# A change to a kernel

A Trainium2 kernel in Tile for eight cores. Each change is traced through the code before it is run; then its result is given, and at the end why.

## The inputs

From the reference program:

~~~python
kernel_name = 'mk_flamingo_gated_d1_seqx_r8_caec54'
~~~

The reference program's inputs, by name, type and shape, before any split over the cores:

~~~text
x: bfloat16 [4, 256, 256]
ctx_1024: bfloat16 [4, 256, 128]
fside_BxSx2_0: bfloat16 [4, 256, 2]
g_xattn: bfloat16 [1]
g_ffn: bfloat16 [1]
L0_xattn_Wq: bfloat16 [256, 256]
L0_xattn_Wkv: bfloat16 [128, 512]
L0_xattn_Wout: bfloat16 [256, 256]
L0_xattn_bout: bfloat16 [256]
L0_ffn_router_weight: bfloat16 [64, 256]
L0_ffn_gate_up_proj: bfloat16 [64, 256, 192]
L0_ffn_down_proj: bfloat16 [64, 96, 256]
~~~

## The kernel

This version passes the check below.

~~~python
import numpy as np
from contextlib import ExitStack
import concourse.bass as bass
import concourse.tile as tile
from concourse import mybir
BF16 = mybir.dt.bfloat16
F16 = mybir.dt.float16
F32 = mybir.dt.float32
ALU = mybir.AluOpType
ACTF = mybir.ActivationFunctionType
PSUM = bass.MemoryType.PSUM
N_CORES = 8
GROUPS = [list(range(N_CORES))]
E, I, D = 64, 96, 256
CAP = 128.0
SHIFT = -3.0
TWO_PI = float(2 * np.pi) * (1 - 2e-7)
MAGIC = 12582912.0
def input_shard_spec():
    return {
        "x": (("core_a", "core_b"), "hbm", None),
        "ctx_1024": (("core_a", "core_b"), None, None),
        "fside_BxSx2_0": (("core_a", "core_b"), None, None),
    }
def _consts():
    upper = np.triu(np.ones((128, 128), np.float16), 1)
    hmask = ((np.arange(128)[:, None] // 8) % 4 == np.arange(4)[None, :]).astype(np.float16)
    p, c = np.arange(128)[:, None], np.arange(8)[None, :]
    after = ((p > c) & (p < 8)).astype(np.float16)
    own = (p == c).astype(np.float16)
    return np.concatenate([upper, np.repeat(hmask, 128, axis=1), after, own], axis=1)
def kernel(tc: tile.TileContext, ins: dict, outs: list) -> None:
    nc = tc.nc
    out = outs[0]
    x, ctx, pos = ins["x"], ins["ctx_1024"], ins["fside_BxSx2_0"]
    wq, wkv = ins["L0_xattn_Wq"], ins["L0_xattn_Wkv"]
    wout, bout = ins["L0_xattn_Wout"], ins["L0_xattn_bout"]
    rw, gu, dn = ins["L0_ffn_router_weight"], ins["L0_ffn_gate_up_proj"], ins["L0_ffn_down_proj"]
    V, A, G = nc.vector, nc.scalar, nc.gpsimd
    with ExitStack() as st:
        st.enter_context(tc.manual_schedule(engines={mybir.EngineType.Activation, mybir.EngineType.DVE, mybir.EngineType.PE}))
        cp = st.enter_context(tc.tile_pool(name="const", bufs=1))
        wk = st.enter_context(tc.tile_pool(name="work", bufs=1))
        pt = st.enter_context(tc.tile_pool(name="ps_t", bufs=2, space=PSUM))
        po = st.enter_context(tc.tile_pool(name="ps_o", bufs=1, space=PSUM))
        pos_sb = cp.tile([128, 2, 2], BF16, name="pos_sb")
        nc.sync.dma_start(out=pos_sb[:], in_=pos[0, :, :].rearrange("(k p) c -> p k c", p=128))
        x_sb = cp.tile([128, D], BF16, name="x_sb")
        nc.sync.dma_start(out=x_sb[:], in_=x[0, :, :])
        ctx_sb = cp.tile([128, 2, 128], BF16, name="ctx_sb")
        nc.sync.dma_start(out=ctx_sb[:], in_=ctx[0, :, :].rearrange("(k p) c -> p k c", p=128))
        wkv_sb = cp.tile([128, 512], BF16, name="wkv_sb")
        nc.sync.dma_start(out=wkv_sb[:], in_=wkv[:, :])
        wq_sb = cp.tile([128, 2, D], BF16, name="wq_sb")
        nc.sync.dma_start(out=wq_sb[:], in_=wq[:, :].rearrange("(p j) c -> p j c", j=2))
        cst = cp.tile([128, 656], F16, name="cst")
        cdram = nc.inline_tensor(_consts(), name="kconst")
        nc.sync.dma_start(out=cst[:], in_=cdram[:, :])
        gts = cp.tile([128, 2], BF16, name="gts")
        nc.sync.dma_start(out=gts[:, 0:1], in_=ins["g_xattn"][:].unsqueeze(0).to_broadcast([128, 1]))
        nc.sync.dma_start(out=gts[:, 1:2], in_=ins["g_ffn"][:].unsqueeze(0).to_broadcast([128, 1]))
        wo_sb = cp.tile([128, 2, D + 1], BF16, name="wo_sb")
        rw_sb = cp.tile([64, D], BF16, name="rw_sb")
        bo_sb = cp.tile([1, D + 1], BF16, name="bo_sb")
        gu_sb, dn_sb = [], []
        for c in range(16):
            es = slice(4 * c, 4 * c + 4)
            g_ = cp.tile([128, 4, 2, 192], BF16, name=f"gu{c}")
            nc.sync.dma_start(out=g_[:], in_=gu[es, :, :].rearrange("e (p j) f -> p e j f", j=2))
            gu_sb.append(g_)
            if c == 0:
                nc.sync.dma_start(out=wo_sb[:, :, 0:D], in_=wout[:, :].rearrange("(j p) c -> p j c", p=128))
                nc.sync.dma_start(out=rw_sb[:], in_=rw[:, :])
                nc.sync.dma_start(out=bo_sb[:, 0:D], in_=bout[:].unsqueeze(0))
        dnv = dn[:, :, :].rearrange("e i h -> (e i) h").rearrange("(b p) h -> p b h", p=128)
        held = []
        for c in range(24):
            d_ = cp.tile([128, 2, D], BF16, name=f"dn{c}")
            ld = nc.sync.dma_start(out=d_[:], in_=dnv[:, 2 * c:2 * c + 2, :])
            dn_sb.append(d_)
            if c >= 4:
                held.append(ld)
        upper = cst[:, 0:128]
        hm_full = cst[:, 128:640].rearrange("p (h q) -> p h q", h=4)
        A.preload_act_table_set("silu_and_others")
        zt = cp.tile([128, 256], BF16, name="zt")
        V.memset(zt[:], 0.0)
        QB = cp.tile([128, 2, 16, 128], F16, name="QB")
        V.memset(QB[:, 0], 0.0)
        V.memset(QB[:, 1, 0:11], 0.0)
        pid_v = nc.snap(nc.vector.partition_id())
        idb = cp.tile([128, 128], BF16, name="idb")
        G.memset(idb[:], 1.0)
        G.affine_select(out=idb[:], in_=idb[:], pattern=[[-1, 128]], compare_op=ALU.is_equal, fill=0.0, base=0, channel_multiplier=1)
        idh = cp.tile([128, 128], F16, name="idh")
        G.tensor_copy(idh[:], idb[:])
        ident = idh[:]
        eps = cp.tile([128, 1], F32, name="eps")
        G.memset(eps[:], 1e-5)
        shift = cp.tile([128, 1], F32, name="shift")
        G.memset(shift[:], SHIFT)
        vaug = cp.tile([128, 2, 32, 9], F16, name="vaug")
        G.memset(vaug[:], 1.0)
        ones = cp.tile([128, 128], F16, name="ones")
        G.memset(ones[:], 1.0)
        G.memset(QB[:, 1, 11:16], 0.0)
        ps = ExitStack()
        pbig = ps.enter_context(tc.tile_pool(name="ps_s", bufs=2, space=PSUM))
        wz = pbig.tile([128, 224], F32, name="wz", tag="s")
        def warm(n, wz=wz):
            for _ in range(n):
                nc.tensor.matmul(wz[:], lhsT=zt[:, 0:128], rhs=zt[:, 0:224], start=True, stop=True)
        warm(16)
        ang = wk.tile([128, 2, 2, 2, 2, 2], F32, name="ang")
        pb = pos_sb[:].unsqueeze(3).to_broadcast([128, 2, 2, 2])
        for h_, fr in ((0, 1.0), (1, 0.01)):
            V.tensor_scalar(ang[:, :, 0, :, h_], pb, fr / (2 * np.pi), 0.0, ALU.mult, ALU.add)
            V.tensor_scalar(ang[:, :, 1, :, h_], pb, fr / (2 * np.pi), 0.25, ALU.mult, ALU.add)
        angf = ang[:].rearrange("a b c d e f -> a (b c d e f)")
        kk = wk.tile([128, 32], F32, name="kk")
        V.tensor_scalar(kk[:], angf, MAGIC, MAGIC, ALU.add, ALU.subtract)
        V.tensor_tensor(kk[:], angf, kk[:], ALU.subtract)
        sc = wk.tile([128, 2, 2, 8], F16, name="sc")
        A.activation(sc[:].rearrange("a b c d -> a (b c d)"), kk[:], ACTF.Sin, scale=TWO_PI)
        A.preload_act_table_set("natural_log_exp_and_others")
        def stats(src, nm):
            stt = wk.tile([128, 6], F32, name=f"st_{nm}")
            V.bn_stats(stt[:], src)
            mv = wk.tile([128, 2], F32, name=f"mv_{nm}")
            V.bn_aggr(mv[:], stt[:])
            return mv
        def rstd(mv, nm):
            rs = wk.tile([128, 1], F32, name=f"rs_{nm}")
            lv = wk.tile([128, 1], F32, name=f"lv_{nm}")
            A.activation(lv[:], mv[:, 1:2], ACTF.Ln, bias=eps[:])
            A.activation(rs[:], lv[:], ACTF.Exp, scale=-0.5)
            return rs
        mv1 = stats(x_sb[:], "1")
        xc = wk.tile([128, D], F16, name="xc")
        V.tensor_scalar(xc[:], x_sb[:], mv1[:, 0:1], None, ALU.subtract)
        rs1 = rstd(mv1, "1")
        scx = wk.tile([128, 3, 2, 16, 8], F16, name="scx")
        V.tensor_copy(
            scx[:, 0:2].rearrange("p t s h d -> p (t s) h d"),
            sc[:].rearrange("p t s d -> p (t s) d").unsqueeze(2).to_broadcast([128, 4, 16, 8]))
        pu = ps.enter_context(tc.tile_pool(name="ps_u", bufs=1, space=PSUM))
        cT_ps = pt.tile([128, 2, 128], BF16, name="cT_ps", tag="t")
        for k in range(2):
            nc.tensor.transpose(cT_ps[:, k, :], ctx_sb[:, k, :], idb[:])
        warm(2)
        cT = cp.tile([128, 256], BF16, name="cT")
        V.tensor_copy(cT[:], cT_ps[:].rearrange("p k c -> p (k c)"))
        xT_ps = pt.tile([128, 2, 128], F16, name="xT_ps", tag="t")
        xcv = xc[:].rearrange("t (p j) -> t p j", j=2)
        for j in range(2):
            nc.tensor.transpose(xT_ps[:, j, :], xcv[:, :, j], ident)
        warm(1)
        xT = wk.tile([128, 2, 128], F16, name="xT")
        V.tensor_copy(xT[:], xT_ps[:])
        wkr = cp.tile([128, D], BF16, name="wkr")
        wk5 = wkv_sb[:, 0:D].rearrange("p (c r) -> p c r", r=2)
        wkr5 = wkr[:].rearrange("p (c r) -> p c r", r=2)
        V.tensor_scalar(wkr5[:, :, 0], wk5[:, :, 1], -1.0, None, ALU.mult)
        V.tensor_copy(wkr5[:, :, 1], wk5[:, :, 0])
        scf = sc[:].rearrange("p t s d -> p t (s d)")
        V.tensor_scalar(scx[:, 2], scf[:, bass.ds(pid_v % 2, 1), :].rearrange("p t (s d) -> p (t s) d", d=8).unsqueeze(2).to_broadcast([128, 2, 16, 8]), rs1[:], None, ALU.mult)
        rp = cp.tile([128, 3, 2, 128], F16, name="rp")
        rpk_ps = pu.tile([128, 2, 2, 128], F16, name="rpk_ps", tag="u")
        for t in range(2):
            for s in range(2):
                nc.tensor.transpose(rpk_ps[:, t, s, :], scx[:, t, s].rearrange("p h d -> p (h d)"), ident)
        V.tensor_copy(rp[:, 0:2], rpk_ps[:])
        warm(3)
        wol = cp.tile([128, 2, 1], BF16, name="wol")
        bol = cp.tile([1, 1], BF16, name="bol")
        kT = cp.tile([128, 2, 2, 128], F16, name="kT")
        qT = wk.tile([128, 2, 128], F16, name="qT")
        def k_mm(m):
            kps = pt.tile([128, 2, 2, 128], F32, name="kps", tag="t")
            for r_, w_ in ((0, wkv_sb), (1, wkr)):
                nc.tensor.matmul(kps[:, r_].rearrange("p t q -> p (t q)"), lhsT=w_[:, m * 128:(m + 1) * 128], rhs=cT[:], start=True, stop=True)
            return kps
        def k_rope(m, kps):
            ka = wk.tile([128, 2, 128], F32, name="ka", tag="ka", bufs=2)
            kb = wk.tile([128, 2, 128], F32, name="kb", tag="kb", bufs=2)
            V.tensor_tensor(ka[:], kps[:, 0], rp[:, 0:2, 1, :], ALU.mult)
            V.tensor_tensor(kb[:], kps[:, 1], rp[:, 0:2, 0, :], ALU.mult)
            V.tensor_tensor(kT[:, m], ka[:], kb[:], ALU.add)
        def q_mm(m):
            qps = pt.tile([128, 2, 128], F32, name="qps", tag="t")
            for r_, w_ in ((0, wq_sb), (1, wqr)):
                for j in range(2):
                    nc.tensor.matmul(qps[:, r_, :], lhsT=w_[:, j, m * 128:(m + 1) * 128], rhs=xT[:, j, :], start=(j == 0), stop=(j == 1))
            return qps
        def q_rope(m, qps):
            qa = wk.tile([128, 128], F32, name="qa", tag="qa", bufs=2)
            qb = wk.tile([128, 128], F32, name="qb", tag="qb", bufs=2)
            V.tensor_tensor(qa[:], qps[:, 0], rp[:, 2, 1, :], ALU.mult)
            V.tensor_tensor(qb[:], qps[:, 1], rp[:, 2, 0, :], ALU.mult)
            V.tensor_tensor(qT[:, m], qa[:], qb[:], ALU.add)
        def rope0(kps, qps):
            ka, kb = (wk.tile([128, 2, 128], F32, name=n_, tag=n_, bufs=2) for n_ in ("ka", "kb"))
            qa, qb = (wk.tile([128, 128], F32, name=n_, tag=n_, bufs=2) for n_ in ("qa", "qb"))
            V.tensor_tensor(ka[:], kps[:, 0], rp[:, 0:2, 1, :], ALU.mult)
            V.tensor_tensor(kb[:], kps[:, 1], rp[:, 0:2, 0, :], ALU.mult)
            V.tensor_tensor(qa[:], qps[:, 0], rp[:, 2, 1, :], ALU.mult)
            V.tensor_tensor(qb[:], qps[:, 1], rp[:, 2, 0, :], ALU.mult)
            V.tensor_tensor(kT[:, 0], ka[:], kb[:], ALU.add)
            V.tensor_tensor(qT[:, 0], qa[:], qb[:], ALU.add)
        def q_block(m, g):
            gs = slice(32 * g, 32 * g + 32)
            V.tensor_tensor(QB[gs, m, 4 * g:4 * g + 4, :], qT[gs, m:m + 1, :].to_broadcast([32, 4, 128]), hm_full[gs], ALU.mult)
        wqr = cp.tile([128, 2, D], BF16, name="wqr")
        wq5 = wq_sb[:].rearrange("p j (c r) -> p (j c) r", r=2)
        wqr5 = wqr[:].rearrange("p j (c r) -> p (j c) r", r=2)
        G.tensor_scalar(wqr5[:, :, 0], wq5[:, :, 1], -1.0, 0.0, ALU.mult, ALU.add)
        G.tensor_copy(wqr5[:, :, 1], wq5[:, :, 0])
        kps = k_mm(0)
        warm(3)
        rpq_ps = pt.tile([128, 2, 128], F16, name="rpq_ps", tag="t")
        for s in range(2):
            nc.tensor.transpose(rpq_ps[:, s, :], scx[:, 2, s].rearrange("p h d -> p (h d)"), ident)
        A.copy(rp[:, 2], rpq_ps[:])
        warm(2)
        qps = q_mm(0)
        warm(11)
        rope0(kps, qps)
        wom = wk.tile([128, 2, 1], F32, name="wom")
        bom = wk.tile([1, 1], F32, name="bom")
        junk = wk.tile([128, D], BF16, name="junk")
        for j in range(2):
            A.activation(junk[:], wo_sb[:, j, 0:D], ACTF.Copy, scale=1.0 / D, accum_out=wom[:, j, :])
        A.activation(junk[0:1], bo_sb[:, 0:D], ACTF.Copy, scale=1.0 / D, accum_out=bom[:])
        for mean, hi, lo in ((wom[:], wo_sb[:, :, D:D + 1], wol[:]), (bom[:], bo_sb[:, D:D + 1], bol[:])):
            G.tensor_copy(hi, mean)
            G.tensor_tensor(lo, mean, hi, ALU.subtract)
        q_block(0, 0)
        vps = pu.tile([128, 2, 256], F32, name="vps", tag="u")
        for k in range(2):
            nc.tensor.matmul(vps[:, k, :], lhsT=cT[:, k * 128:(k + 1) * 128], rhs=wkv_sb[:, 256:512], start=True, stop=True)
        own = cp.tile([8, 128], F16, name="own")
        after = cp.tile([8, 1], F32, name="after")
        rT = cp.tile([128, 2, 64], BF16, name="rT")
        tg = cp.tile([128, 2], F32, name="tg")
        flag = cp.tile([1, 1], mybir.dt.int32, name="flag")
        def run(safe, ps, pbig, pu):
            ops = [po.tile([128, 16, 9], F32, name="ops0", tag="o")]
            SCALE = float(1.0 / np.sqrt(np.float32(8)))
            rec = wk.tile([128, 32, 1], F32, name="rec")
            a32 = wk.tile([128, 32, 8], F32, name="a32")
            ahl = wk.tile([128, 2, 32, 8], F16, name="ahl")
            aT = wk.tile([128, 2, 2, 128], F16, name="aT")
            def scores_fast(n):
                m, g = divmod(n, 4)
                sps = pbig.tile([128, 2, 512], F32, name="sps", tag="s")
                for kt in range(2):
                    nc.tensor.matmul(sps[:, kt, :], lhsT=kT[:, m, kt, :], rhs=QB[:, m, 4 * g:4 * g + 4].rearrange("p h q -> p (h q)"), start=True, stop=True)
                pT = wk.tile([128, 2, 4, 128], F16, name="pT", tag="pT", bufs=3)
                A.activation(pT[:].rearrange("p k h q -> p k (h q)"), sps[:], ACTF.Exp, scale=SCALE, bias=shift[:])
                return pT
            scores = scores_fast
            def scores_safe(n):
                m, g = divmod(n, 4)
                sps = pbig.tile([128, 2, 512], F32, name="sps", tag="s")
                for kt in range(2):
                    nc.tensor.matmul(sps[:, kt, :], lhsT=kT[:, m, kt, :], rhs=QB[:, m, 4 * g:4 * g + 4].rearrange("p h q -> p (h q)"), start=True, stop=True)
                ss = wk.tile([128, 2, 512], F32, name="ss")
                V.tensor_copy(ss[:], sps[:])
                mx = wk.tile([128, 1, 512], F32, name="mx")
                V.tensor_tensor(mx[:, 0], ss[:, 0], ss[:, 1], ALU.max)
                G.partition_all_reduce(mx[:, 0], mx[:, 0], 128, bass.bass_isa.ReduceOp.max)
                V.tensor_tensor(ss[:], ss[:], mx[:].to_broadcast([128, 2, 512]), ALU.subtract)
                pT = wk.tile([128, 2, 4, 128], F16, name="pT", tag="pT", bufs=3)
                A.activation(pT[:].rearrange("p k h q -> p k (h q)"), ss[:], ACTF.Exp, scale=SCALE)
                return pT
            if safe:
                A.preload_act_table_set("natural_log_exp_and_others")
                scores = scores_safe
            def pv(n, pT):
                for h in range(4):
                    for kt in range(2):
                        nc.tensor.matmul(ops[n // 4][:, 4 * (n % 4) + h, :], lhsT=pT[:, kt, h, :], rhs=vaug[:, kt, 4 * n + h, :], start=(kt == 0), stop=(kt == 1))
            def norm(h0, h1):
                hm, n = slice(h0, h1), h1 - h0
                o_ = ops[h0 // 16][:, h0 % 16:h0 % 16 + n, :]
                V.reciprocal(rec[:, hm], o_[:, :, 8:9])
                V.tensor_tensor(ahl[:, 0, hm], o_[:, :, 0:8], rec[:, hm].to_broadcast([128, n, 8]), ALU.mult)
                V.tensor_tensor(a32[:, hm], o_[:, :, 0:8], rec[:, hm].to_broadcast([128, n, 8]), ALU.mult)
                V.tensor_tensor(ahl[:, 1, hm], a32[:, hm], ahl[:, 0, hm], ALU.subtract)
            def attn_T(m):
                hm = slice(16 * m, 16 * m + 16)
                aT_ps = pt.tile([128, 2, 128], F16, name="aT_ps", tag="t")
                for i_ in range(2):
                    nc.tensor.transpose(aT_ps[:, i_, :], ahl[:, i_, hm].rearrange("t h d -> t (h d)"), ident)
                return aT_ps
            def attn_out(m):
                for i_ in range(2):
                    nc.tensor.matmul(xo_ps[:], lhsT=aT[:, m, i_, :], rhs=wo_sb[:, m, :], start=False, stop=False)
                nc.tensor.matmul(xo_ps[:, D:D + 1], lhsT=aT[:, m, 0, :], rhs=wol[:, m, :], start=False, stop=(m == 1))
            pTs = [scores(0)]
            if not safe:
                q_block(0, 1)
            pTs.append(scores(1))
            if not safe:
                for k in range(2):
                    V.tensor_copy(vaug[:, k, :, 0:8], vps[:, k, :].rearrange("p (h d) -> p h d", d=8))
                q_block(0, 2)
                q_block(0, 3)
                kps = k_mm(1)
                qps = q_mm(1)
                k_rope(1, kps)
                q_rope(1, qps)
                for g in range(4):
                    q_block(1, g)
                V.tensor_copy(own[:], cst[0:8, bass.ds(pid_v + 648, 1)].to_broadcast([8, 128]))
                V.tensor_copy(after[:], cst[0:8, bass.ds(pid_v + 640, 1)])
            ops.append(pu.tile([128, 16, 9], F32, name="ops1", tag="u"))
            for n in range(8):
                if n + 2 < 8:
                    pTs.append(scores(n + 2))
                if n == 2 and not safe:
                    eg = wk.tile([128, 2], F32, name="eg")
                    A.activation(eg[:], gts[:], ACTF.Exp, scale=2.0)
                pv(n, pTs[n])
                if n == 2 and not safe:
                    rT_ps = pt.tile([128, 2, 64], BF16, name="rT_ps", tag="t")
                    rwv = rw_sb[:].rearrange("e (p j) -> e p j", j=2)
                    for j in range(2):
                        nc.tensor.transpose(rT_ps[:, j, :], rwv[:, :, j], idb[0:64, 0:64])
                    V.tensor_copy(rT[:], rT_ps[:])
                if n == 3:
                    norm(0, 16)
                    if not safe:
                        V.tensor_scalar(eg[:], eg[:], 1.0, None, ALU.add)
                        V.reciprocal(eg[:], eg[:])
                        V.tensor_scalar(tg[:], eg[:], -2.0, 1.0, ALU.mult, ALU.add)
                    wz3 = pt.tile([128, 224], F32, name="wz3", tag="t")
                if 4 <= n < 7:
                    warm(3, wz3)
                if n == 5:
                    aT_ps = attn_T(0)
                    V.tensor_copy(aT[:, 0], aT_ps[:])
                if n == 6:
                    norm(16, 28)
                    xo_ps = pbig.tile([128, D + 1], F32, name="xo_ps", tag="s")
                    nc.tensor.matmul(xo_ps[:], lhsT=ones[0:1, :], rhs=bo_sb[:], start=True, stop=False)
                    nc.tensor.matmul(xo_ps[:, D:D + 1], lhsT=ones[0:1, :], rhs=bol[:], start=False, stop=False)
                    attn_out(0)
            wz2 = pbig.tile([128, 224], F32, name="wz2", tag="s")
            warm(6, wz2)
            norm(28, 32)
            aT_ps = attn_T(1)
            V.tensor_copy(aT[:, 1], aT_ps[:])
            warm(4, wz2)
            attn_out(1)
            warm(9, wz2)
            mn2 = wk.tile([128, 1], F32, name="mn2")
            V.scalar_tensor_tensor(mn2[:], xo_ps[:, D:D + 1], tg[:, 0:1], mv1[:, 0:1], ALU.mult, ALU.add)
            x1 = cp.tile([128, D], F32, name="x1")
            V.scalar_tensor_tensor(x1[:], xo_ps[:, 0:D], tg[:, 0:1], x_sb[:], ALU.mult, ALU.add)
            xh = wk.tile([128, D], F16, name="xh")
            V.tensor_scalar(xh[:], x1[:], mn2[:], None, ALU.subtract)
            mv2 = stats(x1[:], "2")
            rs2 = rstd(mv2, "2")
            A.preload_act_table_set("silu_and_others")
            xhT = cp.tile([128, 2, 128], F16, name="xhT")
            xlT = cp.tile([128, 2, 128], F16, name="xlT")
            def tr(src, dst):
                t_ps = pt.tile([128, 2, 128], F16, name="t_ps", tag="t")
                sv = src[:].rearrange("t (p j) -> t p j", j=2)
                for j in range(2):
                    nc.tensor.transpose(t_ps[:, j, :], sv[:, :, j], ident)
                V.tensor_copy(dst[:], t_ps[:])
            tr(xh, xhT)
            warm(2, wz2)
            maskx = wk.tile([128, E + 1], F16, name="maskx")
            mask = maskx[:, 0:E]
            xl = wk.tile([128, D], F16, name="xl")
            V.scalar_tensor_tensor(xl[:], x1[:], mn2[:], xh[:], ALU.subtract, ALU.subtract)
            ps.close()
            pgs = ExitStack()
            pg = pgs.enter_context(tc.tile_pool(name="ps_g", bufs=5, space=PSUM))
            hu, hT = [], []
            def gate_up(c):
                gp = pg.tile([128, 2, 192], F32, name="gp", tag="g")
                for j in range(2):
                    nc.tensor.matmul(gp[:], lhsT=xhT[:, j, :], rhs=gu_sb[c // 2][:, 2 * (c % 2):2 * (c % 2) + 2, j, :], start=(j == 0), stop=(j == 1))
                sg = wk.tile([128, 2, 96], F16, name="sg", tag="sg", bufs=4)
                A.activation(sg[:], gp[:, :, 0:96], ACTF.Silu, scale=rs2[:])
                if c % 2 == 0:
                    hu.append(wk.tile([128, 4, 96], F16, name=f"hu{c // 2}"))
                return gp, sg
            def glu(c, gs_):
                gp, sg = gs_
                i_ = V.tensor_tensor(hu[c // 2][:, 2 * (c % 2):2 * (c % 2) + 2, :], gp[:, :, 96:192], sg[:], ALU.mult)
                if c == 3 and not safe:
                    for ld in held:
                        tc.add_manual_dep(ld.ins, i_.ins.name, mybir.DependencyInfo(mybir.DependencyClass.Sync, mybir.DependencyReason.DATA), reason="counts first")
            hws = {}
            def gate(k):
                h_ = wk.tile([128, 4, 96], F16, name="hw", tag="hw", bufs=4)
                eng = G if k % 3 == 2 else V
                eng.tensor_tensor(h_[:], hu[k][:], wg[:, 4 * k:4 * k + 4].unsqueeze(2).to_broadcast([128, 4, 96]), ALU.mult)
                hws[k] = h_
            def turn(k):
                t_ps = pt.tile([128, 3, 128], F16, name="hT_ps", tag="t")
                hf_ = hws.pop(k)[:].rearrange("p e f -> p (e f)")
                for b in range(3):
                    nc.tensor.transpose(t_ps[:, b, :], hf_[:, 128 * b:128 * b + 128], ident)
                o_ = wk.tile([128, 3, 128], F16, name=f"hT{k}")
                if k % 3 == 2:
                    V.tensor_copy(o_[:], t_ps[:])
                else:
                    A.copy(o_[:], t_ps[:])
                hT.append(o_)
            ys = [po.tile([128, 128], F32, name="y0_ps", tag="o")]
            def down(k, hf):
                cs = slice(128 * hf, 128 * hf + 128)
                for b in range(3):
                    t = 3 * k + b
                    nc.tensor.matmul(ys[hf][:], lhsT=hT[k][:, b, :], rhs=dn_sb[t // 2][:, t % 2, cs], start=(t == 0), stop=(t == 47))
            q = [gate_up(0)]
            tr(xl, xlT)
            q.append(gate_up(1))
            lg_ps = pt.tile([128, E], F32, name="lg_ps", tag="t")
            i_ = 0
            for t_ in (xhT, xlT):
                for j in range(2):
                    nc.tensor.matmul(lg_ps[:], lhsT=t_[:, j, :], rhs=rT[:, j, :], start=(i_ == 0), stop=(i_ == 3))
                    i_ += 1
            bad = wk.tile([128, 32], F32, name="bad")
            nbad = wk.tile([128, 1], F32, name="nbad")
            V.tensor_scalar(bad[:], rec[:, :, 0], 16.0, None, ALU.is_gt)
            V.scalar_tensor_tensor(bad[:], rec[:, :, 0], 1.0 / 60000.0, bad[:], ALU.is_lt, ALU.add, accum_out=nbad[:])
            V.tensor_scalar(maskx[:, E:E + 1], nbad[:], 0.0, None, ALU.is_gt)
            lg = wk.tile([128, E], F32, name="lg")
            V.tensor_copy(lg[:], lg_ps[:])
            top = wk.tile([128, 8], F32, name="top")
            V.max(top[:], lg[:])
            rep = wk.tile([128, E], F32, name="rep")
            V.match_replace(rep[:], top[:], lg[:], -3.0e38)
            V.tensor_tensor(mask, rep[:], lg[:], ALU.not_equal)
            for c in range(2, 5):
                q.append(gate_up(c))
            cn_ps = pt.tile([8, E + 1], F32, name="cn_ps", tag="t")
            nc.tensor.matmul(cn_ps[:], lhsT=ones[:, 0:8], rhs=maskx[:], start=True, stop=True)
            glu(0, q[0])
            glu(1, q[1])
            mine = wk.tile([8, E + 1], F16, name="mine")
            V.tensor_scalar(mine[:, 0:E], cn_ps[:, 0:E], after[:], None, ALU.mult)
            V.tensor_copy(mine[:, E:E + 1], cn_ps[:, E:E + 1])
            every = wk.tile([8, 8, E + 1], F16, name="every")
            with tc.collective(replica_groups=GROUPS, shared_outs=[every[:]], sems=1) as cc:
                (recv,) = cc.sems
                cc.remote_dma_broadcast_einops(every[:], mine[:], remote_sem=recv, repeat="R p f -> S p R f")
                cc.wait_inc(recv, 16, acquire=[every[:]])
            for c in range(2, 5):
                glu(c, q[c])
            LAG = 18
            wg = wk.tile([128, E], F16, name="wg")
            hrs, nmx, den, rden = (wk.tile([128, 1], F32, name=n_) for n_ in ("hrs", "nmx", "den", "rden"))
            th, th1, ex, w1 = (wk.tile([128, E], F32, name=n_) for n_ in ("th", "th1", "ex", "w1"))
            for c in range(5, 32):
                g_ = gate_up(c)
                glu(c, g_)
                if c == 5:
                    V.tensor_scalar(hrs[:], rs2[:], 0.5, None, ALU.mult)
                if c == 6:
                    V.tensor_scalar(nmx[:], top[:, 0:1], hrs[:], -1.0, ALU.mult, ALU.mult)
                if c == 7:
                    A.activation(th[:], lg[:], ACTF.Tanh, bias=nmx[:], scale=hrs[:])
                if c == 8:
                    V.tensor_scalar(th1[:], th[:], -1.0, 1.0, ALU.mult, ALU.add)
                if c == 9:
                    V.reciprocal(th1[:], th1[:])
                if c == 10:
                    V.scalar_tensor_tensor(th1[:], th[:], 1.0, th1[:], ALU.add, ALU.mult)
                if c == 11:
                    V.scalar_tensor_tensor(ex[:], th1[:], 1.0, mask, ALU.mult, ALU.mult, accum_out=den[:])
                if c == 12:
                    V.reciprocal(rden[:], den[:])
                if c == 13:
                    V.tensor_scalar(w1[:], ex[:], rden[:], rs2[:], ALU.mult, ALU.mult)
                if c == LAG - 2:
                    pos_ps = pt.tile([128, E], F32, name="pos_ps", tag="t")
                    nc.tensor.matmul(pos_ps[:], lhsT=upper, rhs=mask, start=True, stop=False)
                    for r_ in range(8):
                        nc.tensor.matmul(pos_ps[:], lhsT=own[:], rhs=every[:, r_, 0:E], start=False, stop=(r_ == 7))
                    V.scalar_tensor_tensor(wg[:], pos_ps[:], CAP, w1[:], ALU.is_lt, ALU.mult)
                    gate(0)
                if c == LAG + 2 and not safe:
                    fsum = wk.tile([1, 1], F32, name="fsum")
                    V.tensor_reduce(fsum[:], every[0:1, :, E], mybir.AxisListType.X, ALU.add)
                    V.tensor_copy(flag[:], fsum[:])
                if c >= LAG - 1:
                    k = c - LAG
                    gate(k + 2) if k + 2 < 16 and k >= 0 else None
                    if k == -1:
                        gate(1)
                    else:
                        turn(k)
                    if k >= 2:
                        down(k - 2, 0)
            ys.append(pg.tile([128, 128], F32, name="y1_ps", tag="g"))
            turn(14)
            down(12, 0)
            turn(15)
            down(13, 0)
            down(14, 0)
            for k in range(3):
                down(k, 1)
            down(15, 0)
            for k in range(3, 16):
                down(k, 1)
            allo = cp.tile([128, 8, D], BF16, name="allo")
            om = cp.tile([128, 2, 128], BF16, name="om")
            ov = out[:, :, :].rearrange("b s d -> (b s) d").rearrange("(r p) d -> p r d", p=128)
            for hf in range(2):
                cs = slice(128 * hf, 128 * hf + 128)
                V.scalar_tensor_tensor(om[:, hf], ys[hf][:], tg[:, 1:2], x1[:, cs], ALU.mult, ALU.add)
                with tc.collective(replica_groups=GROUPS, shared_outs=[allo[:, :, cs]], sems=1) as cc:
                    (recv,) = cc.sems
                    cc.remote_dma_broadcast_einops(allo[:, :, cs], om[:, hf], remote_sem=recv, repeat="R p f -> S p R f")
                    cc.wait_inc(recv, 16, acquire=[allo[:, :, cs]])
            nc.sync.dma_start(out=ov[:, :, :], in_=allo[:])
            pgs.close()
        run(False, ps, pbig, pu)
        redo = nc.values_load(flag[:], min_val=0, max_val=1024, skip_runtime_bounds_check_because="a count of at most 8 x 128 rows")
        with tc.If(redo != 0, preferred_fallthrough_block=False):
            ps = ExitStack()
            pbig = ps.enter_context(tc.tile_pool(name="ps_s2", bufs=2, space=PSUM))
            pu = ps.enter_context(tc.tile_pool(name="ps_u2", bufs=1, space=PSUM))
            run(True, ps, pbig, pu)
~~~

## The check

Each version is built for the chip and then run in the instruction-level simulator with its race detector on. The run must end, and the outputs must be finite and agree with the reference within bounds. A version can fail by a data race, a semaphore race, a deadlock, NaN or inf, wrong values, a read of memory that it has not written, or a refusal by the build. The simulator fills memory that was never written with NaN and refuses most reads of bytes that still belong to an earlier tile. Tile gives a tile its slot at its first write; tiles of one tag take their slots in the order in which the code first writes them, while other ready work may be reordered; a deadlock over slots is found when the kernel is built. The race detector takes semaphore waits and drains, with what follows from them, as order. Queue order serves between TensorE's matmuls and transposes, except in the row-tile case below; on another engine it does not order a compute instruction's write after an earlier compute instruction's read, whatever the distance. It also counts as data races, when nothing orders them, two engines on one PSUM bank and 32-partition quadrant, reads included; two matmuls from different row tiles of one tiling mode into one bank and quadrant; and two Pool instructions in which different Q7 cores both read or both write the same 16 partitions, the cores being counted from each operand's start partition. A wait on an engine's compute instruction covers its earlier compute instructions. Most reads of SBUF or PSUM bytes last written under another tensor's name are refused, padding included.

## Change 1, to the kernel above

~~~diff
--- before.py
+++ after.py
@@ -13,7 +13,7 @@
 GROUPS = [list(range(N_CORES))]
 E, I, D = 64, 96, 256
 CAP = 128.0
-SHIFT = -3.0
+SHIFT = -30.0
 TWO_PI = float(2 * np.pi) * (1 - 2e-7)
 MAGIC = 12582912.0
 def input_shard_spec():
~~~

### Trace

1. One hunk. `SHIFT = -3.0` becomes `SHIFT = -30.0`. The constant is used in one place, `G.memset(shift[:], SHIFT)`, which fills the `[128, 1]` F32 tile `shift`. That tile is read by the `Exp` activation in `scores_fast`. No shape, slot, PSUM bank, semaphore or index moves.

2. Legality and order. The instruction is still `A.activation(pT..., sps[:], ACTF.Exp, scale=SCALE, bias=shift[:])`: a PSUM source, an F16 SBUF output and an F32 `[128, 1]` bias. The writer of `shift` is the same G memset, under the same name, before the first read. Instruction order and waits up to the `If` are identical. Only numbers change.

3. Values of the first trip, `scores(0)`. The Trainium skill gives the activation as func(scale * in + bias), computed in fp32, so each element is exp(s·0.3536 − 30). At score 0 this is about 9.4e-14. The output `pT` is F16, whose smallest subnormal is about 6e-8, and anything under about 3e-8 rounds to zero. A nonzero element needs a scaled score above 30 − 17.3, about 12.7. The old bias gave exp(−3) = 0.05, far inside the F16 range.

4. Could the scores be that large? The old form had to keep every `rec` between 1/60000 and 16 to avoid the redo, so denominators stayed under 60000 and scaled scores under about 14. Even a score of 14 gives 1.1e-7 now, barely a subnormal. For x that is centred and scaled by `rs1`, with ordinary weights, scores of order one are expected. Across 8 cores × 128 rows × 32 heads, practically every row then has 256 zero weights. The drawn inputs are not printed, so this rests on ordinary magnitudes.

5. Trip n = 0 of `pv`: `pT` of zeros against `vaug`, whose column 8 is 1.0 and whose columns 0..7 hold v. All nine columns of `ops0` come out 0.0. The middle trip n = 3 ends the same way and leads to `norm(0, 16)`. There `V.reciprocal(rec[:, hm], o_[:, :, 8:9])` takes 1/0 and gives inf. Then `ahl[:, 0, hm]` is 0 · inf = NaN, and `a32` likewise. The last trips feed `norm(16, 28)` and `norm(28, 32)` in the same way.

6. Does something guard the division? The only test is `V.tensor_scalar(bad[:], rec[:, :, 0], 16.0, None, ALU.is_gt)`. It reads `rec` long after `norm` and marks the row; it does not stop the NaN. The NaN goes through `attn_T`, `xo_ps`, `x1`, `stats`, `lg_ps`, the gate-up matmuls and `om` into `allo`, and the first `nc.sync.dma_start(out=ov...)` stores it.

7. Does the redo heal the output? inf > 16 gives 1, so `nbad` is 32 per row and `maskx[:, E]` is 1. `cn_ps[:, E]` is a separate column of the ones matmul, so NaN in the logits does not reach it: it is 128. It is copied to `mine` and broadcast, `fsum` is 8 × 128 = 1024, and `flag` is 1024, exactly `max_val=1024`. All cores see the same sum, so all eight take `tc.If(redo != 0)` together.

8. Inside, `run(True, ...)` uses `scores_safe`, which subtracts the column maximum and has no `shift`. Each denominator is at least about 1, so `rec` is at most about 1. `kT`, `QB`, `vaug`, `rT`, `tg`, `own` and `after` come from the first run; none of them depends on `pT`, so they are finite. Arithmetically the second pass rewrites `out` with right values. The final output alone could therefore be finite, provided the branch itself runs cleanly.

9. Does the NaN on the way matter then? The check names outputs as finite, and the failure class covers NaN or inf met on the way. The inf in `rec` and the NaN in `ahl` are produced by the unconditional fast pass on every core, before the branch is reached. A simulator that inspects for non-finite values meets the inf in `rec` first.

10. Weighing. No order, space or legality fault appears in the one changed constant. The zero denominator is near certain on every schedule, and the first non-finite value arises at `norm(0, 16)`. The open point is whether an intermediate NaN that the redo later overwrites is tolerated; if so, the forecast would be a pass through the redo. The likelier outcome is a stop on inf or NaN in the fast pass.

Verdict before the run: it produces NaN or inf (chance of passing: 28 in 100).

### Result

The version produced NaN or inf.

~~~text
concourse.bass_interp.WorkerFailure: Worker process crashed during simulation: 1 (exit code 1), 2 (exit code 1), 3 (exit code 1), 4 (exit code 1), 5 (exit code 1), 6 (exit code 1), 7 (exit code 1), 8 (exit code 1)
Worker 1 raised bass_rust.NonfiniteError: rec_371 has 16384 nonfinite elements, 100%
(The other workers' errors are in this exception's `raised`, and on stderr.)
~~~

## Why change 1 failed

Another version passed the same check. Against the failing version:

~~~diff
--- before.py
+++ after.py
@@ -256,7 +256,7 @@
                 for kt in range(2):
                     nc.tensor.matmul(sps[:, kt, :], lhsT=kT[:, m, kt, :], rhs=QB[:, m, 4 * g:4 * g + 4].rearrange("p h q -> p (h q)"), start=True, stop=True)
                 pT = wk.tile([128, 2, 4, 128], F16, name="pT", tag="pT", bufs=3)
-                A.activation(pT[:].rearrange("p k h q -> p k (h q)"), sps[:], ACTF.Exp, scale=SCALE, bias=shift[:])
+                A.activation(pT[:].rearrange("p k h q -> p k (h q)"), sps[:], ACTF.Exp, scale=SCALE, bias=shift[:], saturate=True)
                 return pT
             scores = scores_fast
             def scores_safe(n):
@@ -283,7 +283,8 @@
             def norm(h0, h1):
                 hm, n = slice(h0, h1), h1 - h0
                 o_ = ops[h0 // 16][:, h0 % 16:h0 % 16 + n, :]
-                V.reciprocal(rec[:, hm], o_[:, :, 8:9])
+                V.tensor_scalar(rec[:, hm], o_[:, :, 8:9], 1e-20, None, ALU.max)
+                V.reciprocal(rec[:, hm], rec[:, hm])
                 V.tensor_tensor(ahl[:, 0, hm], o_[:, :, 0:8], rec[:, hm].to_broadcast([128, n, 8]), ALU.mult)
                 V.tensor_tensor(a32[:, hm], o_[:, :, 0:8], rec[:, hm].to_broadcast([128, n, 8]), ALU.mult)
                 V.tensor_tensor(ahl[:, 1, hm], a32[:, hm], ahl[:, 0, hm], ALU.subtract)
~~~

The cause is `SHIFT = -30.0`. `scores_fast` writes exp(SCALE·s − 30) into the F16 tile `pT`. At score 0 that is about 9.4e-14, while the smallest F16 subnormal is about 6e-8, so the weights round to zero unless a scaled score passes about 12.7.

`pv` then sums zeros, including the column that `vaug` fills with 1.0. `V.reciprocal(rec[:, hm], o_[:, :, 8:9])` divides by zero and `rec` becomes inf. "rec_371 ... 100%" fits zero denominators in every head written by then; the first writer is likely `norm(0, 16)`, the call not being named. With −3.0 the weights stayed near 0.05.

Hunk 2 removes the fault: `ALU.max` with 1e-20 makes `rec` 1e20 and 0 · 1e20 is 0. That is above 16.0, so `flag` becomes 1024 and `scores_safe` recomputes the output. The underflow stays; the fallback supplies the answer. Hunk 1 does not act on the underflow, and this shift does not cause overflow. The arithmetic comes from the code, the stop at the first inf from the message.

On a chip only the checker objects: inf also exceeds 16.0, so by the code the redo would rewrite `out` (not run).

The trace in hindsight. The forecast was right. Steps 3 and 5 decided it: F16 underflow, then 1/0 at `norm`.

Step 6 is false in "The only test is `V.tensor_scalar(bad[:], rec[:, :, 0], 16.0, None, ALU.is_gt)`": a second line tests `rec` against `1.0 / 60000.0` with `ALU.is_lt`. It also comes after `norm`, so the finding holds.

The other numbers recount: 30 − 17.3 = 12.7, 32 bad heads a row, 8 × 128 = 1024. Step 4 guessed at the size of the drawn scores; the 100% in the message bears it out. Step 10's doubt, whether a value that the redo overwrites is tolerated, is settled: it is not. The failing run stopped before the redo of steps 7 and 8.

To carry over. When an exponent's shift changes, compute the typical weight against the smallest value of the output dtype, and follow a zero sum into the reciprocal. A later fallback does not help if the checker stops at the first inf.
